# A change to a kernel

A Trainium2 kernel in raw Bass. Each change is traced through the code before it is run; then its result is given, and at the end why.

## The inputs

From the reference program:

~~~python
kernel_name = 'mk_gnn_preln_d1_gnn_r8_3833f6'
~~~

The reference program's inputs, by name, type and shape:

~~~text
x: float32 [12500, 160]
src: int32 [200000]
dst: int32 [200000]
edge_attr_4: float32 [200000, 4]
edge_attr_64: float32 [200000, 64]
node_vec1: float32 [12500, 1]
L0_gnn_lin1_ws: float32 [64, 64]
L0_gnn_lin1_wv: float32 [32, 32]
L0_gnn_fc_w1: float32 [64, 64]
L0_gnn_fc_w2: float32 [64, 224]
L0_gnn_sc_ws: float32 [64, 96]
L0_gnn_sc_wv: float32 [32, 32]
L0_gnn_lin2_ws: float32 [96, 96]
L0_gnn_lin2_wv: float32 [128, 32]
~~~

## The kernel

This version passes the check below.

~~~python
import math
from contextlib import ExitStack
import concourse.bass as bass
from concourse import mybir
F32 = mybir.dt.float32
I32 = mybir.dt.int32
ALU = mybir.AluOpType
ACT = mybir.ActivationFunctionType
AX = mybir.AxisListType
P = 128
NODES, EDGES, FEAT = 12500, 200000, 160
NS, NV, HID, WNUM = 64, 32, 64, 224
VEC = 3 * NV
OUTS = 96
NODE_TILES = -(-NODES // P)
NODES_PAD = NODE_TILES * P
GROUP = 7
NODE_ITERS = NODE_TILES // (2 * GROUP)
assert NODE_ITERS * 2 * GROUP == NODE_TILES
TILES_W = 3
SLOTS = 64
STEP_TILES = 2 * TILES_W
PAIRS = STEP_TILES // 2
STEPS = -(-EDGES // (STEP_TILES * P))
STEPS += STEPS % 2
ITERS = STEPS // 2
TILES = (STEPS + 1) * STEP_TILES
WINDOWS = 2 * (STEPS + 1)
ACC_COLS = NODES_PAD + SLOTS
PASSES = -(-NODES // SLOTS)
M_C, M_A, M_B, M_D, M_F, MSG = 0, 96, 160, 224, 320, 416
W_AB, W_C, W_F, W_D = 0, 128, 160, 192
TURNED_AT = (0, 192, 96)
HALF = 160
BANK = 512
SC_S = 1.0 / math.sqrt(64.0)
SC_V = 1.0 / math.sqrt(32.0)
LIN2 = 0.25 / math.sqrt(HID)
LIN2_S = LIN2 / math.sqrt(96.0)
LIN2_V = LIN2 / math.sqrt(128.0)
def build(nc, x, a_t, src_t, dst_t, ea_t, es_t, lin1_ws, lin1_wv, fc_w1, fc_w2, sc_ws, sc_wv,
          lin2_ws, lin2_wv, y):
    table = nc.dram_tensor("h_table", (NODES_PAD, FEAT), F32, kind="Internal").ap()
    ctx = ExitStack()
    with ctx:
        def sb(name, shape, dt=F32):
            return ctx.enter_context(nc.sbuf_tensor(name, shape, dt))
        k = dict(
            ident=sb("ident", [P, P]), iota=sb("iota", [P, SLOTS]),
            wv=sb("wv", [P, 5, OUTS]), ws=sb("ws", [P, 3, OUTS]),
            fc1=sb("fc1", [P, P]), fc2=sb("fc2", [P, WNUM]),
            l1s=sb("l1s", [NS, NS]), l1v=sb("l1v", [VEC, VEC]),
            scs=sb("scs", [NS, OUTS]), scv=sb("scv", [VEC, OUTS]),
            a=sb("a", [P, NODE_TILES]),
            src=sb("src_sb", [P, TILES], I32), ea=sb("ea", [P, TILES, 4]),
            rel=sb("rel", [P, TILES]),
            base=sb("base", [1, 2 + WINDOWS], I32), span=sb("span", [1, 1], I32),
            acc=sb("acc", [OUTS, 2, ACC_COLS]),
        )
        setup(nc, k, a_t, src_t, dst_t, ea_t, lin1_ws, lin1_wv, fc_w1, fc_w2, sc_ws, sc_wv,
              lin2_ws, lin2_wv)
        node_stage(nc, k, x, table)
        with ExitStack() as inner:
            bufs = edge_buffers(nc, inner)
            edge_pass(nc, k, bufs, table, es_t, "first")
            further_passes(nc, k, bufs, table, es_t)
        finish_stage(nc, k, x, y)
def setup(nc, k, a_t, src_t, dst_t, ea_t, lin1_ws, lin1_wv, fc_w1, fc_w2, sc_ws, sc_wv,
          lin2_ws, lin2_wv):
    chunks = [(c, min(P, WINDOWS - c)) for c in range(0, WINDOWS, P)]
    nch = len(chunks)
    with ExitStack() as ctx:
        def sb(name, shape, dt=F32):
            return ctx.enter_context(nc.sbuf_tensor(name, shape, dt))
        def sem(name):
            return ctx.enter_context(nc.semaphore(name))
        dst_i = sb("dst_i", [P, TILES], I32)
        least = sb("least", [P, WINDOWS])
        most = sb("most", [P, WINDOWS])
        ends = sb("ends", [P, 2, nch])
        width = sb("width", [P, 2])
        diag = sb("diag", [P, nch, P])
        base_all = sb("base_all", [P, WINDOWS])
        ones = sb("ones", [P, P])
        turned = [ctx.enter_context(nc.psum_tensor(f"turned{n}", [P, nch, P], F32)) for n in range(2)]
        spread = ctx.enter_context(nc.psum_tensor("spread", [P, 2 * BANK], F32))
        s_zero = sem("zeroed")
        s_ident = sem("ident_ready")
        s_w = sem("weights_in")
        s_dst = sem("dst_in")
        s_tab = sem("tables_in")
        s_ends = sem("window_ends_ready")
        s_turned = sem("ends_turned")
        s_diag = sem("diag_ready")
        s_spread = sem("bases_spread")
        s_width = sem("width_ready")
        s_wturned = sem("width_turned")
        s_chain = sem("vector_chain")
        block = ctx.enter_context(nc.Block())
        loads = []
        @block.sync
        def _(sp):
            sp.dma_start(dst_i[:, :], dst_t).then_inc(s_dst, 16)
            sp.wait_ge(s_zero, 4)
            wv, ws = k["wv"], k["ws"]
            to = [
                (k["fc1"][0:64, 0:64], fc_w1), (k["fc1"][64:128, 64:128], fc_w1),
                (k["fc2"][0:64, :], fc_w2), (k["fc2"][64:128, :], fc_w2),
                (k["l1s"][:, :], lin1_ws), (k["scs"][:, :], sc_ws),
                (ws[64:128, 0, :], lin2_ws[0:64, :]),
                (ws[32:64, 1, :], lin2_ws[64:96, :]), (ws[32:64, 2, :], lin2_ws[64:96, :]),
                (ws[64:96, 2, :], lin2_ws[64:96, :]),
            ]
            for c in range(3):
                d = slice(NV * c, NV * c + NV)
                to += [(k["l1v"][d, d], lin1_wv), (k["scv"][d, d], sc_wv)]
                to += [(wv[0:64, c, d], lin2_wv[0:64, :])]
                o1, o2 = [n for n in range(3) if n != c]
                to += [(wv[64:96, c, NV * o2:NV * o2 + NV], lin2_wv[96:128, :]),
                       (wv[96:128, c, NV * o1:NV * o1 + NV], lin2_wv[96:128, :])]
            to += [(wv[0:32, 3, 32:64], lin2_wv[64:96, :]), (wv[32:64, 3, 64:96], lin2_wv[64:96, :]),
                   (wv[64:96, 4, 0:32], lin2_wv[64:96, :])]
            for dst, of in to:
                sp.dma_start(dst, of).then_inc(s_w, 16)
            loads.append(len(to))
            sp.wait_ge(s_tab, 48)
        @block.scalar
        def _(act):
            act.dma_start(k["src"][:, :], src_t).then_inc(s_tab, 16)
            act.dma_start(k["ea"][:, :, :], ea_t).then_inc(s_tab, 16)
            act.dma_start(k["a"][:, :], a_t).then_inc(s_tab, 16)
        @block.gpsimd
        def _(pool):
            pool.memset(k["ident"][:, :], 0.0).then_inc(s_ident, 1)
            pool.wait_ge(s_ident, 1)
            pool.affine_select(out=k["ident"][:, :], in_=k["ident"][:, :], compare_op=ALU.not_equal,
                               fill=1.0, base=0, pattern=[[-1, P]], channel_multiplier=1)\
                .then_inc(s_ident, 1)
            pool.iota(k["iota"][:, :], pattern=[[1, SLOTS]], base=0, channel_multiplier=0,
                      allow_small_or_imprecise_dtypes=True).then_inc(s_ident, 1)
            pool.memset(ones[:, :], 1.0).then_inc(s_ident, 1)
            pool.memset(k["acc"][:, :, NODES_PAD:ACC_COLS], 0.0).then_inc(s_ident, 1)
        @block.vector
        def _(dve):
            for t in ("wv", "ws"):
                dve.memset(k[t][:, :, :], 0.0).then_inc(s_zero, 1)
            dve.memset(k["fc1"][:, :], 0.0).then_inc(s_zero, 1)
            dve.memset(k["l1v"][:, :], 0.0)
            dve.memset(k["scv"][:, :], 0.0).then_inc(s_zero, 1)
            dve.memset(ends[:, :, :], 0.0).then_inc(s_chain, 1)
            dve.wait_ge(s_dst, 16)
            dve.tensor_copy(k["rel"][:, :], dst_i[:, :]).then_inc(s_chain, 1)
            dve.wait_ge(s_chain, 2)
            by_window = k["rel"][:, :].rearrange("p (w t) -> p w t", t=TILES_W)
            dve.tensor_reduce(least[:, :], by_window, axis=AX.X, op=ALU.min).then_inc(s_ends, 1)
            dve.tensor_reduce(most[:, :], by_window, axis=AX.X, op=ALU.max).then_inc(s_ends, 1)
            dve.wait_ge(s_turned, 2)
            for n, op in ((0, ALU.min), (1, ALU.max)):
                for j, (_, m) in enumerate(chunks):
                    dve.tensor_reduce(ends[0:m, n, j:j + 1], turned[n][0:m, j, :], axis=AX.X, op=op)\
                       .then_inc(s_chain, 1)
            dve.wait_ge(s_chain, 2 + 2 * nch)
            dve.wait_ge(s_ident, 3)
            for j in range(nch):
                last = dve.tensor_scalar(diag[:, j, :], k["ident"][:, :], ends[:, 0, j:j + 1], None, ALU.mult)
                last.then_inc(s_diag, 1)
            dve.tensor_sub(ends[:, 1, :], ends[:, 1, :], ends[:, 0, :]).then_inc(s_chain, 1)
            dve.wait_ge(s_chain, 3 + 2 * nch)
            dve.tensor_reduce(width[:, 0:1], ends[:, 1, :], axis=AX.X, op=ALU.max).then_inc(s_width, 1)
            dve.wait_ge(s_spread, 1)
            dve.tensor_copy(base_all[:, :], spread[:, 0:WINDOWS]).then_inc(s_chain, 1)
            dve.memset(k["base"][:, 0:2], NODES_PAD)
            dve.wait_ge(s_chain, 4 + 2 * nch)
            dve.tensor_copy(k["base"][:, 2:2 + WINDOWS], base_all[0:1, :])
            dve.tensor_tensor(by_window, by_window,
                              base_all[:, :].unsqueeze(2).broadcast_to([P, WINDOWS, TILES_W]),
                              ALU.subtract)
            dve.wait_ge(s_wturned, 1)
            dve.tensor_reduce(width[0:1, 1:2], spread[0:1, 2 * BANK - P:2 * BANK], axis=AX.X, op=ALU.max)\
               .then_inc(s_chain, 1)
            dve.wait_ge(s_chain, 5 + 2 * nch)
            dve.tensor_copy(k["span"][:, :], width[0:1, 1:2])
            dve.wait_ge(s_w, 16 * loads[0])
            dve.tensor_scalar_mul(k["l1s"][:, :], k["l1s"][:, :], SC_S)
            dve.tensor_scalar_mul(k["l1v"][:, :], k["l1v"][:, :], SC_V)
            dve.tensor_scalar_mul(k["scs"][:, :], k["scs"][:, :], SC_S)
            dve.tensor_scalar_mul(k["scv"][:, :], k["scv"][:, :], SC_V)
            wv, ws = k["wv"], k["ws"]
            dve.tensor_scalar_mul(ws[:, :, :], ws[:, :, :], LIN2_S).then_inc(s_chain, 1)
            dve.tensor_scalar_mul(wv[:, :, :], wv[:, :, :], LIN2_V).then_inc(s_chain, 1)
            dve.wait_ge(s_chain, 7 + 2 * nch)
            dve.tensor_scalar_mul(ws[32:64, 1:3, :], ws[32:64, 1:3, :], 1.0 / math.sqrt(3.0))
            dve.tensor_scalar_mul(ws[64:96, 2, :], ws[64:96, 2, :], 1.0 / math.sqrt(3.0))
            half = 1.0 / math.sqrt(2.0)
            for c in range(3):
                o1, o2 = [n for n in range(3) if n != c]
                for row, d, i in ((64, o1, o2), (96, o2, o1)):
                    w = wv[row:row + 32, c, NV * i:NV * i + NV]
                    plus = (d, c) == ((i + 1) % 3, (i + 2) % 3)
                    dve.tensor_scalar_mul(w, w, half if plus else -half)
        @block.tensor
        def _(pe):
            pe.wait_ge(s_ident, 2)
            for n, ends_of in enumerate((least, most)):
                pe.wait_ge(s_ends, n + 1)
                for j, (c, m) in enumerate(chunks):
                    last = pe.transpose(turned[n][0:m, j, :], ends_of[:, c:c + m], k["ident"][:, :])
                last.then_inc(s_turned, 1)
            pe.wait_ge(s_ident, 4)
            pe.wait_ge(s_diag, nch)
            for j, (c, m) in enumerate(chunks):
                last = pe.matmul(spread[:, c:c + m], ones[:, :], diag[:, j, 0:m], start=True, stop=True)
            last.then_inc(s_spread, 1)
            pe.wait_ge(s_width, 1)
            pe.wait_ge(s_chain, 4 + 2 * nch)
            pe.transpose(spread[0:1, 2 * BANK - P:2 * BANK], width[:, 0:1], k["ident"][:, :])\
              .then_inc(s_wturned, 1)
def node_stage(nc, k, x, table):
    TURN = 2 * GROUP
    x_v = x.rearrange("(t p) f -> p t f", p=P)
    table_v = table.rearrange("(t p) f -> p t f", p=P)
    with ExitStack() as ctx:
        def sb(name, shape, dt=F32):
            return ctx.enter_context(nc.sbuf_tensor(name, shape, dt))
        def sem(name):
            return ctx.enter_context(nc.semaphore(name))
        def pb(name):
            return ctx.enter_context(nc.psum_tensor(name, [P, BANK], F32))
        xin = sb("xin", [P, TURN, FEAT])
        stats = sb("stats", [P, TURN, 6])
        mv = sb("mv", [P, TURN, 2])
        std = sb("std", [P, TURN])
        rstd = sb("rstd", [P, TURN])
        shift = sb("shift", [P, TURN])
        h = sb("h", [P, TURN, FEAT])
        hts = sb("hts", [NS, 2, P])
        htv = sb("htv", [VEC, 2, P])
        rows = sb("rows", [P, TURN, FEAT])
        ps_t = [pb(f"node_turned{n}") for n in range(2)]
        ps_r = [pb(f"node_rows{n}") for n in range(2)]
        ps_s = [pb(f"node_self{n}") for n in range(2)]
        x_in = [sem(f"x_in{g}") for g in range(2)]
        stats_ok = sem("stats_ready")
        stats_seen = sem("stats_seen")
        mv_ok = sem("mean_var_ready")
        var_ok = sem("var_ready")
        std_ok = sem("std_ready")
        rstd_ok = sem("rstd_ready")
        shift_ok = sem("shift_ready")
        h_ok = sem("h_ready")
        turned = sem("h_turned")
        ht_ok = sem("hT_ready")
        lin_ok = sem("linear1_done")
        rows_ok = sem("rows_ready")
        self_ok = sem("self_kept")
        out_done = [sem(f"rows_out{g}") for g in range(2)]
        block = ctx.enter_context(nc.Block())
        def load(sp, turn, g):
            sp.dma_start(xin[:, g * GROUP:(g + 1) * GROUP, :],
                         x_v[:, bass.ds(turn * TURN + g * GROUP, GROUP), :]).then_inc(x_in[g], 16)
        @block.sync
        def _(sp):
            for g in range(2):
                load(sp, 0, g)
            with sp.Fori(0, NODE_ITERS - 1) as i:
                for g in range(2):
                    sp.wait_ge(h_ok, i * TURN + (g + 1) * GROUP)
                    load(sp, i + 1, g)
        @block.gpsimd
        def _(pool):
            with pool.Fori(0, NODE_ITERS) as i:
                for g in range(2):
                    pool.wait_ge(rows_ok, i * TURN + (g + 1) * GROUP)
                    pool.dma_start(table_v[:, bass.ds(i * TURN + g * GROUP, GROUP), :],
                                   rows[:, g * GROUP:(g + 1) * GROUP, :]).then_inc(out_done[g], 16)
            for g in range(2):
                pool.wait_ge(out_done[g], 16 * NODE_ITERS)
        @block.vector
        def _(dve):
            with dve.Fori(0, NODE_ITERS) as i:
                for g in range(2):
                    grp = slice(g * GROUP, (g + 1) * GROUP)
                    dve.wait_ge(x_in[g], 16 * i + 16)
                    for t in range(g * GROUP, (g + 1) * GROUP):
                        dve.bn_stats(stats[:, t, :], xin[:, t, :]).then_inc(stats_ok, 1)
                    dve.wait_ge(stats_ok, i * TURN + (g + 1) * GROUP)
                    dve.sem_inc(stats_seen, 1)
                    for t in range(g * GROUP, (g + 1) * GROUP):
                        dve.bn_aggr(mv[:, t, :], stats[:, t, :]).then_inc(mv_ok, 1)
                    dve.wait_ge(mv_ok, i * TURN + (g + 1) * GROUP)
                    dve.tensor_scalar_add(std[:, grp], mv[:, grp, 1], 1e-5).then_inc(var_ok, 1)
                for g in range(2):
                    grp = slice(g * GROUP, (g + 1) * GROUP)
                    dve.wait_ge(std_ok, 2 * i + g + 1)
                    dve.reciprocal(rstd[:, grp], std[:, grp]).then_inc(rstd_ok, 1)
                    dve.wait_ge(rstd_ok, 2 * i + g + 1)
                    dve.scalar_tensor_tensor(out=shift[:, grp], in0=mv[:, grp, 0], scalar=-1.0,
                                             in1=rstd[:, grp], op0=ALU.mult, op1=ALU.mult)\
                       .then_inc(shift_ok, 1)
                def row(t):
                    dve.wait_ge(lin_ok, i * TURN + t + 1)
                    dve.tensor_scalar(rows[:, t, :], ps_r[t % 2][:, 0:FEAT],
                                      k["a"][:, bass.ds(i * TURN + t, 1)], None, ALU.mult)\
                       .then_inc(rows_ok, 1)
                for t in range(TURN):
                    dve.wait_ge(turned, i * TURN + t + 1)
                    dve.tensor_copy(hts[:, t % 2, :], ps_t[t % 2][0:NS, 0:P])
                    dve.tensor_copy(htv[:, t % 2, :], ps_t[t % 2][0:VEC, P:2 * P]).then_inc(ht_ok, 1)
                    if t:
                        row(t - 1)
                row(TURN - 1)
                dve.wait_ge(out_done[0], 16 * i + 16)
                dve.wait_ge(out_done[1], 16 * i + 16)
        @block.scalar
        def _(act):
            with act.Fori(0, NODE_ITERS) as i:
                for g in range(2):
                    grp = slice(g * GROUP, (g + 1) * GROUP)
                    act.wait_ge(var_ok, 2 * i + g + 1)
                    act.activation(std[:, grp], std[:, grp], ACT.Sqrt).then_inc(std_ok, 1)
                def keep(t):
                    act.wait_ge(lin_ok, i * TURN + t + 1)
                    act.activation(k["acc"][:, :, bass.ds((i * TURN + t) * P, P)],
                                   ps_s[t % 2][0:OUTS, 0:2 * P].rearrange("p (a n) -> p a n", a=2),
                                   ACT.Copy).then_inc(self_ok, 1)
                for t in range(TURN):
                    if t % GROUP == 0:
                        act.wait_ge(shift_ok, 2 * i + t // GROUP + 1)
                    act.activation(h[:, t, :], xin[:, t, :], ACT.Relu, bias=shift[:, t:t + 1],
                                   scale=rstd[:, t:t + 1]).then_inc(h_ok, 1)
                    if t >= 2:
                        keep(t - 2)
                keep(TURN - 2)
                keep(TURN - 1)
        @block.tensor
        def _(pe):
            with pe.Fori(0, NODE_ITERS) as i:
                def turn(t):
                    pe.wait_ge(h_ok, i * TURN + t + 1)
                    pe.transpose(ps_t[t % 2][0:VEC, P:2 * P], h[:, t, NS:FEAT], k["ident"][:, :])
                    pe.transpose(ps_t[t % 2][0:NS, 0:P], h[:, t, 0:NS], k["ident"][:, :])\
                      .then_inc(turned, 1)
                turn(0)
                for t in range(TURN):
                    if t + 1 < TURN:
                        turn(t + 1)
                    pe.wait_ge(ht_ok, i * TURN + t + 1)
                    if t >= 2:
                        pe.wait_ge(rows_ok, i * TURN + t - 1)
                        pe.wait_ge(self_ok, i * TURN + t - 1)
                    hs, hv = hts[:, t % 2, :], htv[:, t % 2, :]
                    pe.matmul(ps_r[t % 2][:, 0:NS], hs, k["l1s"][:, :], start=True, stop=True)
                    pe.matmul(ps_r[t % 2][:, NS:FEAT], hv, k["l1v"][:, :], start=True, stop=True)
                    pe.matmul(ps_s[t % 2][0:OUTS, 0:P], k["scv"][:, :], hv, start=True, stop=True)
                    pe.matmul(ps_s[t % 2][0:OUTS, P:2 * P], k["scs"][:, :], hs, start=True, stop=True)\
                      .then_inc(lin_ok, 1)
                pe.wait_ge(rows_ok, i * TURN + TURN)
                pe.wait_ge(self_ok, i * TURN + TURN)
def edge_buffers(nc, ctx):
    def sb(name, shape, dt=F32):
        return ctx.enter_context(nc.sbuf_tensor(name, shape, dt))
    def pb(name, banks=1):
        return ctx.enter_context(nc.psum_tensor(name, [P, banks * BANK], F32))
    def sem(name):
        return ctx.enter_context(nc.semaphore(name))
    return dict(
        idx=sb("idx", [P, 2, STEP_TILES], I32),
        rows=sb("gathered", [P, 2, STEP_TILES, FEAT]),
        est=sb("edge_scalars", [P, 2, PAIRS * P]),
        hid=sb("hidden", [P, 2, PAIRS * P]),
        hot=sb("onehot", [P, STEP_TILES, SLOTS]),
        s=sb("weighted_onehot", [P, 2, STEP_TILES, 4, SLOTS]),
        msg=sb("messages", [P, 2, 2, MSG]),
        sums=sb("sums", [P, 2, 2 * HALF]),
        turned=sb("sums_turned", [P, 2, 3, P]),
        zeros=sb("zeros", [P, 3 * P]),
        w_ps=pb("weights_ps", 4), sum_ps=[pb("sums_ps_a"), pb("sums_ps_b")],
        ht_ps=pb("hidden_or_turned_ps"), out_ps=pb("out_ps"),
        zeroed=sem("zeros_ready"), primed=sem("pipeline_primed"),
        est_in=[sem(f"edge_scalars_in{u}") for u in range(2)],
        idx_ok=sem("indices_ready"), gathers_begun=sem("gathers_begun"),
        rows_in=[sem(f"rows_gathered{u}") for u in range(2)],
        hid_mm=sem("hidden_product_done"), hid_ok=sem("hidden_ready"),
        w_mm=sem("weights_done"),
        hot_ok=sem("onehot_ready"), s_ok=sem("weighted_onehot_ready"),
        msg_ok=sem("messages_ready"),
        sum_mm=sem("window_summed"), sum_ok=sem("sums_copied"),
        turn_mm=sem("sums_turned_ps"), turn_ok=sem("sums_turned_copied"),
        out_mm=sem("linear2_done"), out_added=sem("window_added"),
    )
EDGE_SEMS = ("zeroed", "primed", "est_in", "idx_ok", "gathers_begun", "rows_in", "hid_mm", "hid_ok", "w_mm", "hot_ok",
             "s_ok", "msg_ok", "sum_mm", "sum_ok", "turn_mm", "turn_ok", "out_mm", "out_added")
def edge_pass(nc, k, b, table, es_t, name):
    with ExitStack() as ctx:
        block = ctx.enter_context(nc.Block(name=f"edges_{name}"))
        def load_scalars(sp, step, u):
            sp.dma_start(b["est"][:, u, :], es_t[bass.ds(step, 1), :, :].rearrange("s p e -> p (s e)"))\
              .then_inc(b["est_in"][u], 16)
        @block.sync
        def _(sp):
            for u in range(2):
                load_scalars(sp, u, u)
            with sp.Fori(0, ITERS - 1) as i:
                for u in range(2):
                    sp.wait_ge(b["hid_mm"], 2 * i + u + 1)
                    load_scalars(sp, 2 * i + 2 + u, u)
            sp.wait_ge(b["hid_mm"], STEPS - 1)
            load_scalars(sp, STEPS, 0)
            sp.wait_ge(b["est_in"][0], 16 * (ITERS + 1))
        @block.gpsimd
        def _(pool):
            pool.memset(b["zeros"][:, :], 0.0).then_inc(b["zeroed"], 1)
            def gather(step, u, nth):
                pool.tensor_copy(b["idx"][:, u, :], k["src"][:, bass.ds(step * STEP_TILES, STEP_TILES)])\
                    .then_inc(b["idx_ok"], 1)
                pool.wait_ge(b["idx_ok"], nth)
                pool.sem_inc(b["gathers_begun"], 1)
                for t in range(STEP_TILES):
                    pool.indirect_dma_start(
                        b["rows"][:, u, t, :], None, table[:, :],
                        bass.IndirectOffsetOnAxis(ap=b["idx"][:, u, t:t + 1], axis=0))\
                        .then_inc(b["rows_in"][u], 16)
            for u in range(2):
                gather(u, u, u + 1)
            with pool.Fori(0, ITERS - 1) as i:
                for u in range(2):
                    pool.wait_ge(b["msg_ok"], (2 * i + u) * PAIRS + PAIRS)
                    gather(2 * i + 2 + u, u, 2 * i + u + 3)
        @block.scalar
        def _(act):
            def hidden(u, n):
                act.wait_ge(b["hid_mm"], n)
                act.activation(b["hid"][:, u, :], b["ht_ps"][:, 0:PAIRS * P], ACT.Silu,
                               scale=1.0 / math.sqrt(64.0)).then_inc(b["hid_ok"], 1)
            def copy_sums(half, window):
                act.wait_ge(b["sum_mm"], window + 1)
                act.activation(b["sums"][:, half, :], b["sum_ps"][half][:, 0:2 * HALF], ACT.Copy)\
                   .then_inc(b["sum_ok"], 1)
            def copy_turned(half, flush):
                act.wait_ge(b["turn_mm"], flush)
                act.activation(b["turned"][:, half, :, :],
                               b["ht_ps"][:, 0:3 * P].rearrange("p (a n) -> p a n", a=3), ACT.Copy)\
                   .then_inc(b["turn_ok"], 1)
            act.wait_ge(b["zeroed"], 1)
            act.activation(b["turned"][:, 0, :, :],
                           b["zeros"][:, :].rearrange("p (a n) -> p a n", a=3), ACT.Copy)\
               .then_inc(b["primed"], 1)
            act.activation(b["sums"][:, 1, :], b["zeros"][:, 0:2 * HALF], ACT.Copy)\
               .then_inc(b["sum_ok"], 1)
            hidden(0, 1)
            with act.Fori(0, ITERS) as i:
                for u in range(2):
                    step = 2 * i + u
                    copy_turned(1, 2 * step + 1)
                    hidden(1 - u, step + 2)
                    copy_sums(0, 2 * step)
                    copy_turned(0, 2 * step + 2)
                    copy_sums(1, 2 * step + 1)
            copy_turned(1, 2 * STEPS + 1)
        @block.vector
        def _(dve):
            def onehots(step, u, nth):
                dve.tensor_tensor(
                    b["hot"][:, :, :],
                    k["iota"][:, :].unsqueeze(1).broadcast_to([P, STEP_TILES, SLOTS]),
                    k["rel"][:, bass.ds(step * STEP_TILES, STEP_TILES)].unsqueeze(2)
                    .broadcast_to([P, STEP_TILES, SLOTS]), ALU.is_equal).then_inc(b["hot_ok"], 1)
                dve.wait_ge(b["hot_ok"], nth)
                dve.tensor_tensor(
                    b["s"][:, u, :, :, :],
                    b["hot"][:, :, :].unsqueeze(2).broadcast_to([P, STEP_TILES, 4, SLOTS]),
                    k["ea"][:, bass.ds(step * STEP_TILES, STEP_TILES), :].unsqueeze(3)
                    .broadcast_to([P, STEP_TILES, 4, SLOTS]), ALU.mult).then_inc(b["s_ok"], 1)
            def messages(u, p, slot, pair):
                dve.wait_ge(b["w_mm"], pair + 1)
                m = b["msg"][:, slot, :, :]
                w = b["w_ps"][:, 2 * slot * BANK:(2 * slot + 2) * BANK].rearrange("p (t c) -> p t c", t=2)
                g = b["rows"][:, u, 2 * p:2 * p + 2, :]
                dve.tensor_tensor(
                    m[:, :, M_A:M_A + 2 * NS].rearrange("p t (k c) -> p t k c", k=2),
                    w[:, :, W_AB:W_AB + 2 * NS].rearrange("p t (k c) -> p t k c", k=2),
                    g[:, :, 0:NS].unsqueeze(2).broadcast_to([P, 2, 2, NS]), ALU.mult)
                for at, of in ((M_C, W_C), (M_D, W_D), (M_F, W_F)):
                    last = dve.tensor_tensor(
                        m[:, :, at:at + VEC].rearrange("p t (k c) -> p t k c", k=3),
                        w[:, :, of:of + NV].unsqueeze(2).broadcast_to([P, 2, 3, NV]),
                        g[:, :, NS:FEAT].rearrange("p t (k c) -> p t k c", k=3), ALU.mult)
                last.then_inc(b["msg_ok"], 1)
            def add(flush, base):
                dve.wait_ge(b["out_mm"], flush + 1)
                a = k["acc"][:, :, bass.ds(base, SLOTS)]
                dve.tensor_tensor(a, a, b["out_ps"][0:OUTS, 0:2 * SLOTS].rearrange("p (a n) -> p a n", a=2),
                                  ALU.add).then_inc(b["out_added"], 1)
            def bases(first, n):
                return nc.values_load_multi_w_load_instructions(
                    k["base"][0:1, bass.ds(first, n)], engines=(mybir.EngineType.DVE,), min_val=0,
                    max_val=NODES_PAD, skip_runtime_bounds_check_because="least dst, or the pad")[1]
            onehots(0, 0, 1)
            with dve.Fori(0, ITERS) as i:
                at = bases(4 * i, 4)
                for u in range(2):
                    step = 2 * i + u
                    dve.wait_ge(b["rows_in"][u], (i + 1) * 16 * STEP_TILES)
                    messages(u, 0, (PAIRS * u) % 2, PAIRS * step)
                    add(2 * step, at[2 * u])
                    messages(u, 1, (PAIRS * u + 1) % 2, PAIRS * step + 1)
                    dve.wait_ge(b["s_ok"], step + 1)
                    onehots(step + 1, 1 - u, step + 2)
                    messages(u, 2, (PAIRS * u + 2) % 2, PAIRS * step + 2)
                    add(2 * step + 1, at[2 * u + 1])
            at = bases(2 * STEPS, 2)
            add(2 * STEPS, at[0])
            add(2 * STEPS + 1, at[1])
        @block.tensor
        def _(pe):
            def hidden(u, nth):
                pe.wait_ge(b["est_in"][u], 16 * nth)
                pe.matmul(b["ht_ps"][:, 0:PAIRS * P], k["fc1"][:, :], b["est"][:, u, :],
                          start=True, stop=True).then_inc(b["hid_mm"], 1)
            def weights(u, p, slot):
                for t in range(2):
                    half = slice(64 * t, 64 * t + 64)
                    last = pe.matmul(b["w_ps"][:, (2 * slot + t) * BANK:(2 * slot + t) * BANK + WNUM],
                                     b["hid"][half, u, p * P:(p + 1) * P], k["fc2"][half, :],
                                     start=True, stop=True)
                last.then_inc(b["w_mm"], 1)
            def sum_tile(u, t, slot):
                first, end = t % TILES_W == 0, t % TILES_W == TILES_W - 1
                ps = b["sum_ps"][t // TILES_W]
                m = b["msg"][:, slot, t % 2, :]
                s0, sx, sy, sz = (b["s"][:, u, t, c, :] for c in range(4))
                dxz_fy = m[:, M_D:M_D + 6 * NV].rearrange("p (k c) -> p k c", c=2 * NV)[:, :, 0:NV]
                lo, hi = ps[0:64, :], ps[64:128, :]
                for out, lhs, rhs, start, stop in (
                    (lo[:, HALF:2 * HALF], s0, m[:, M_C:M_C + HALF], first, end),
                    (hi[:, HALF + NV:2 * HALF], sz, m[:, M_B:M_B + P], first, end),
                    (lo[:, 0:NS], sx, m[:, M_B:M_B + NS], False, end),
                    (hi[:, 0:NS], sy, m[:, M_B:M_B + NS], False, end),
                    (lo[:, NS:HALF], sx, m[:, M_D + NV:M_D + 4 * NV], False, end),
                    (hi[:, NS:HALF], sy, dxz_fy, False, end),
                    (hi[:, HALF:HALF + NV], sz, m[:, M_F + 2 * NV:MSG], False, end),
                ):
                    last = pe.matmul(out, lhs, rhs, start=start, stop=stop, skip_group_check=True)
                return last
            def turn(half):
                sums = b["sums"][:, half, :]
                for n, c in enumerate(TURNED_AT):
                    last = pe.transpose(b["ht_ps"][:, n * P:(n + 1) * P], sums[:, c:c + P], k["ident"][:, :])
                last.then_inc(b["turn_mm"], 1)
            def linear2(half):
                t = b["turned"][:, half, :, :]
                lo, hi = slice(0, SLOTS), slice(SLOTS, P)
                wv, ws = k["wv"], k["ws"]
                vec = [(wv[:, 0, :], t[:, 0, lo]), (wv[:, 1, :], t[:, 0, hi]), (wv[:, 3, :], t[:, 1, lo]),
                       (wv[:, 2, :], t[:, 1, hi]), (wv[:, 4, :], t[:, 2, lo])]
                sca = [(ws[:, 0, :], t[:, 1, lo]), (ws[:, 1, :], t[:, 2, lo]), (ws[:, 2, :], t[:, 2, hi])]
                for n, (w, r) in enumerate(vec):
                    pe.matmul(b["out_ps"][0:OUTS, lo], w, r, start=n == 0, stop=n == len(vec) - 1)
                for n, (w, r) in enumerate(sca):
                    last = pe.matmul(b["out_ps"][0:OUTS, hi], w, r, start=n == 0, stop=n == len(sca) - 1)
                last.then_inc(b["out_mm"], 1)
            hidden(0, 1)
            pe.wait_ge(b["primed"], 1)
            linear2(0)
            pe.wait_ge(b["hid_ok"], 1)
            weights(0, 0, 0)
            weights(0, 1, 1)
            pe.wait_ge(b["s_ok"], 1)
            with pe.Fori(0, ITERS) as i:
                for u in range(2):
                    step = 2 * i + u
                    even = (PAIRS * u) % 2
                    pe.wait_ge(b["msg_ok"], PAIRS * step + 1)
                    sum_tile(u, 0, even)
                    pe.wait_ge(b["sum_ok"], 2 * step + 1)
                    turn(1)
                    sum_tile(u, 1, even)
                    weights(u, 2, even)
                    pe.wait_ge(b["turn_ok"], 2 * step + 1)
                    hidden(1 - u, i + 1 + u)
                    pe.wait_ge(b["msg_ok"], PAIRS * step + 2)
                    sum_tile(u, 2, 1 - even).then_inc(b["sum_mm"], 1)
                    pe.wait_ge(b["out_added"], 2 * step + 1)
                    linear2(1)
                    sum_tile(u, 3, 1 - even)
                    pe.wait_ge(b["hid_ok"], step + 2)
                    weights(1 - u, 0, 1 - even)
                    pe.wait_ge(b["sum_ok"], 2 * step + 2)
                    turn(0)
                    pe.wait_ge(b["msg_ok"], PAIRS * step + 3)
                    sum_tile(u, 4, even)
                    sum_tile(u, 5, even).then_inc(b["sum_mm"], 1)
                    weights(1 - u, 1, even)
                    pe.wait_ge(b["turn_ok"], 2 * step + 2)
                    pe.wait_ge(b["out_added"], 2 * step + 2)
                    linear2(0)
            pe.wait_ge(b["sum_ok"], 2 * STEPS + 1)
            turn(1)
            pe.wait_ge(b["turn_ok"], 2 * STEPS + 1)
            pe.wait_ge(b["out_added"], 2 * STEPS + 1)
            linear2(1)
def further_passes(nc, k, b, table, es_t):
    widest = nc.values_load(k["span"][0:1, 0:1], min_val=0, max_val=NODES - 1,
                            skip_runtime_bounds_check_because="a difference of two dst")
    with nc.If(widest >= SLOTS):
        with nc.Fori(1, PASSES) as n:
            with nc.If(widest >= n * SLOTS):
                with ExitStack() as ctx:
                    block = ctx.enter_context(nc.Block(name="move_windows"))
                    @block.vector
                    def _(dve):
                        dve.tensor_scalar_add(k["rel"][:, :], k["rel"][:, :], -float(SLOTS))
                        dve.tensor_scalar(k["base"][:, :], k["base"][:, :], float(SLOTS), float(NODES_PAD),
                                          ALU.add, ALU.min)
                    @block.gpsimd
                    def _(pool):
                        for name in EDGE_SEMS:
                            sems = b[name] if isinstance(b[name], list) else [b[name]]
                            for s in sems:
                                pool.sem_clear(s)
                edge_pass(nc, k, b, table, es_t, "further")
def finish_stage(nc, k, x, y):
    TURN = 2 * GROUP
    x_v = x.rearrange("(t p) f -> p t f", p=P)
    y_v = y.rearrange("(t p) f -> p t f", p=P)
    with ExitStack() as ctx:
        def sb(name, shape, dt=F32):
            return ctx.enter_context(nc.sbuf_tensor(name, shape, dt))
        def sem(name):
            return ctx.enter_context(nc.semaphore(name))
        xin = sb("x_again", [P, TURN, FEAT])
        part = sb("acc_part", [OUTS, 2, 2, P])
        sig = sb("sigmoid", [P, 2, OUTS])
        gated = sb("gated", [P, 2, FEAT])
        out = sb("out_rows", [P, TURN, FEAT])
        ps = [ctx.enter_context(nc.psum_tensor(f"pre_ps{n}", [P, BANK], F32)) for n in range(2)]
        x_in = [sem(f"x_again_in{g}") for g in range(2)]
        part_ok = sem("part_ready")
        pre_ok = sem("pre_ready")
        sig_ok = sem("sigmoid_ready")
        gated_ok = sem("gated_ready")
        rows_ok = sem("out_rows_ready")
        out_done = [sem(f"out_done{g}") for g in range(2)]
        block = ctx.enter_context(nc.Block())
        def load(sp, turn, g):
            sp.dma_start(xin[:, g * GROUP:(g + 1) * GROUP, :],
                         x_v[:, bass.ds(turn * TURN + g * GROUP, GROUP), :]).then_inc(x_in[g], 16)
        @block.sync
        def _(sp):
            for g in range(2):
                load(sp, 0, g)
            with sp.Fori(0, NODE_ITERS - 1) as i:
                for g in range(2):
                    sp.wait_ge(rows_ok, i * TURN + (g + 1) * GROUP)
                    load(sp, i + 1, g)
        @block.gpsimd
        def _(pool):
            with pool.Fori(0, NODE_ITERS) as i:
                for g in range(2):
                    pool.wait_ge(rows_ok, i * TURN + (g + 1) * GROUP)
                    pool.dma_start(y_v[:, bass.ds(i * TURN + g * GROUP, GROUP), :],
                                   out[:, g * GROUP:(g + 1) * GROUP, :]).then_inc(out_done[g], 16)
            for g in range(2):
                pool.wait_ge(out_done[g], 16 * NODE_ITERS)
        @block.scalar
        def _(act):
            with act.Fori(0, NODE_ITERS) as i:
                def part_of(t):
                    act.activation(part[:, t % 2, :, :], k["acc"][:, :, bass.ds((i * TURN + t) * P, P)],
                                   ACT.Copy).then_inc(part_ok, 1)
                part_of(0)
                for t in range(TURN):
                    if t + 1 < TURN:
                        if t >= 1:
                            act.wait_ge(pre_ok, i * TURN + t)
                        part_of(t + 1)
                    act.wait_ge(pre_ok, i * TURN + t + 1)
                    if t >= 2:
                        act.wait_ge(gated_ok, i * TURN + t - 1)
                    act.activation(sig[:, t % 2, :], ps[t % 2][:, OUTS:2 * OUTS], ACT.Sigmoid,
                                   scale=k["a"][:, bass.ds(i * TURN + t, 1)]).then_inc(sig_ok, 1)
                act.wait_ge(gated_ok, i * TURN + TURN)
        @block.tensor
        def _(pe):
            with pe.Fori(0, NODE_ITERS) as i:
                for t in range(TURN):
                    pe.wait_ge(part_ok, i * TURN + t + 1)
                    if t >= 2:
                        pe.wait_ge(gated_ok, i * TURN + t - 1)
                    for n in range(2):
                        last = pe.transpose(ps[t % 2][:, n * OUTS:(n + 1) * OUTS], part[:, t % 2, n, :],
                                            k["ident"][0:OUTS, 0:OUTS])
                    last.then_inc(pre_ok, 1)
                pe.wait_ge(gated_ok, i * TURN + TURN)
        @block.vector
        def _(dve):
            with dve.Fori(0, NODE_ITERS) as i:
                for t in range(TURN):
                    if t % GROUP == 0:
                        dve.wait_ge(x_in[t // GROUP], 16 * i + 16)
                    a = k["a"][:, bass.ds(i * TURN + t, 1)]
                    dve.wait_ge(sig_ok, i * TURN + t + 1)
                    dve.scalar_tensor_tensor(out=gated[:, t % 2, 0:NS], in0=ps[t % 2][:, OUTS:OUTS + NS],
                                             scalar=a, in1=sig[:, t % 2, 0:NS], op0=ALU.mult, op1=ALU.mult)
                    dve.scalar_tensor_tensor(
                        out=gated[:, t % 2, NS:FEAT].rearrange("p (i c) -> p i c", i=3),
                        in0=ps[t % 2][:, 0:VEC].rearrange("p (i c) -> p i c", i=3), scalar=a,
                        in1=sig[:, t % 2, NS:OUTS].unsqueeze(1).broadcast_to([P, 3, NV]),
                        op0=ALU.mult, op1=ALU.mult).then_inc(gated_ok, 1)
                    dve.wait_ge(gated_ok, i * TURN + t + 1)
                    dve.tensor_add(out[:, t, :], gated[:, t % 2, :], xin[:, t, :]).then_inc(rows_ok, 1)
                dve.wait_ge(out_done[0], 16 * i + 16)
                dve.wait_ge(out_done[1], 16 * i + 16)
def kernel(x, src, dst, edge_attr_4, edge_attr_64, node_vec1, L0_gnn_lin1_ws, L0_gnn_lin1_wv,
           L0_gnn_fc_w1, L0_gnn_fc_w2, L0_gnn_sc_ws, L0_gnn_sc_wv, L0_gnn_lin2_ws, L0_gnn_lin2_wv):
    import numpy as np
    import concourse.bacc as bacc
    from concourse.bass_utils import run_bass_kernel_spmd
    x = np.asarray(x)
    nodes = np.zeros((NODES_PAD, FEAT), np.float32)
    nodes[:NODES, :NS] = x[:, :NS]
    nodes[:NODES, NS:] = x[:, NS:].reshape(NODES, NV, 3).transpose(0, 2, 1).reshape(NODES, VEC)
    attr = np.zeros((NODES_PAD,), np.float32)
    attr[:NODES] = np.asarray(node_vec1)[:, 0]
    more = TILES * P - EDGES
    tiled = lambda v: np.ascontiguousarray(v.reshape(TILES, P).T)
    scalars = np.zeros((STEPS + 1, PAIRS, 2, P, NS), np.float32)
    scalars.reshape(-1, NS)[:EDGES] = np.asarray(edge_attr_64)
    ea = np.pad(np.asarray(edge_attr_4), ((0, more), (0, 0)))
    arrays = dict(
        x=nodes, node_attr=np.ascontiguousarray(attr.reshape(NODE_TILES, P).T),
        src=tiled(np.pad(np.asarray(src), (0, more))),
        dst=tiled(np.pad(np.asarray(dst), (0, more), mode="edge")),
        edge_attr=np.ascontiguousarray(ea.reshape(TILES, P, 4).transpose(1, 0, 2)),
        edge_scalars=np.ascontiguousarray(scalars.transpose(0, 2, 4, 1, 3).reshape(STEPS + 1, P, PAIRS * P)),
        lin1_ws=L0_gnn_lin1_ws, lin1_wv=L0_gnn_lin1_wv, fc_w1=L0_gnn_fc_w1, fc_w2=L0_gnn_fc_w2,
        sc_ws=L0_gnn_sc_ws, sc_wv=L0_gnn_sc_wv, lin2_ws=L0_gnn_lin2_ws, lin2_wv=L0_gnn_lin2_wv)
    arrays = {f"in_{n}": np.ascontiguousarray(v) for n, v in arrays.items()}
    nc = bacc.Bacc("TRN2", target_bir_lowering=False, num_devices=1)
    args = [nc.dram_tensor(n, v.shape, mybir.dt.from_np(v.dtype), kind="ExternalInput").ap()
            for n, v in arrays.items()]
    args.append(nc.dram_tensor("y", (NODES_PAD, FEAT), F32, kind="ExternalOutput").ap())
    build(nc, *args)
    got = np.asarray(run_bass_kernel_spmd(nc, [arrays], core_ids=[0]).results[0]["y"])[:NODES]
    out = np.empty((NODES, FEAT), np.float32)
    out[:, :NS] = got[:, :NS]
    out[:, NS:] = got[:, NS:].reshape(NODES, 3, NV).transpose(0, 2, 1).reshape(NODES, VEC)
    return out
~~~

## The check

Each version is built for the chip and then run in the instruction-level simulator with its race detector on. The run must end, and the outputs must be finite and agree with the reference within bounds. A version can fail by a data race, a semaphore race, a deadlock, NaN or inf, wrong values, a read of memory that it has not written, or a refusal by the build. The simulator fills memory that was never written with NaN and refuses most reads of bytes that still belong to an earlier tile.

## Change 1, to the kernel above

~~~diff
--- before.py
+++ after.py
@@ -426,6 +426,8 @@
                 for u in range(2):
                     pool.wait_ge(b["msg_ok"], (2 * i + u) * PAIRS + PAIRS)
                     gather(2 * i + 2 + u, u, 2 * i + u + 3)
+            for u in range(2):
+                pool.wait_ge(b["rows_in"][u], ITERS * 16 * STEP_TILES)
         @block.scalar
         def _(act):
             def hidden(u, n):
@@ -600,20 +602,25 @@
             pe.wait_ge(b["out_added"], 2 * STEPS + 1)
             linear2(1)
 def further_passes(nc, k, b, table, es_t):
-    widest = nc.values_load(k["span"][0:1, 0:1], min_val=0, max_val=NODES - 1,
-                            skip_runtime_bounds_check_because="a difference of two dst")
-    with nc.If(widest >= SLOTS):
-        with nc.Fori(1, PASSES) as n:
-            with nc.If(widest >= n * SLOTS):
+    def widest():
+        return nc.values_load(k["span"][0:1, 0:1], min_val=0, max_val=NODES - 1,
+                              skip_runtime_bounds_check_because="a difference of two dst")
+    with nc.If(widest() >= SLOTS):
+        with nc.Fori(1, PASSES):
+            with nc.If(widest() >= SLOTS):
+                nc.all_engine_barrier()
                 with ExitStack() as ctx:
                     block = ctx.enter_context(nc.Block(name="move_windows"))
                     @block.vector
                     def _(dve):
                         dve.tensor_scalar_add(k["rel"][:, :], k["rel"][:, :], -float(SLOTS))
+                        dve.tensor_scalar_add(k["span"][:, :], k["span"][:, :], -float(SLOTS))
                         dve.tensor_scalar(k["base"][:, :], k["base"][:, :], float(SLOTS), float(NODES_PAD),
                                           ALU.add, ALU.min)
                     @block.gpsimd
                     def _(pool):
+                        for s in b["rows_in"]:
+                            pool.dma_reset(range(s.num, s.num + 1))
                         for name in EDGE_SEMS:
                             sems = b[name] if isinstance(b[name], list) else [b[name]]
                             for s in sems:
@@ -717,6 +724,10 @@
     import concourse.bacc as bacc
     from concourse.bass_utils import run_bass_kernel_spmd
     x = np.asarray(x)
+    order = np.arange(EDGES)
+    order[1500*128:1501*128], order[1507*128:1508*128] = order[1507*128:1508*128].copy(), order[1500*128:1501*128].copy()
+    order[1200*128:1201*128], order[1204*128:1205*128] = order[1204*128:1205*128].copy(), order[1200*128:1201*128].copy()
+    src, dst, edge_attr_4, edge_attr_64 = (np.asarray(v)[order] for v in (src, dst, edge_attr_4, edge_attr_64))
     nodes = np.zeros((NODES_PAD, FEAT), np.float32)
     nodes[:NODES, :NS] = x[:, :NS]
     nodes[:NODES, NS:] = x[:, NS:].reshape(NODES, NV, 3).transpose(0, 2, 1).reshape(NODES, VEC)
~~~

### Trace

1. The hunks in order.
   - `edge_pass`, gpsimd: two waits on `rows_in[u]` for `ITERS * 16 * STEP_TILES` after the gather loop.
   - `further_passes`: `widest` becomes a function that loads `span` again at each use. The inner test becomes `>= SLOTS`, and an all-engine barrier follows it.
   - `move_windows`, vector: an added subtraction of 64 from `span` (int32, [1,1]).
   - `move_windows`, gpsimd: `pool.dma_reset` over the two `rows_in` semaphores, ahead of the clears.
   - `kernel`: a permutation swaps edge tiles 1500 with 1507 and 1200 with 1204, in all four edge arrays.

2. Sizes. 200000/768 gives 261 steps, rounded up to 262, so `ITERS` = 131, `TILES` = 263·6 = 1578 and `WINDOWS` = 526. There are 1562.5 tiles of real edges, so all four swapped tiles hold real edges. The permutation swaps equal slices, with copies taken on the right side. The same `order` is applied to src, dst and both attributes, so the sum per node is unchanged apart from rounding order.

3. Does the permutation make the further pass run? The one-pass design points to sorted dst. At the average of 16 edges per node, one tile would cover about 8 nodes. Window 500 (tiles 1500–1502) now holds 1507, 1501 and 1502, at that average about 56 nodes. Window 502 (1506–1508) holds 1506, 1500 and 1508, at that average about 9·8 = 72 nodes. At that average window 400 spans about 32 and window 401 about 48. So at that average `span` is about 72, which is at least 64, and at least one further pass is expected. That path must now be traced as live code.

4. Pool's added wait. Each u receives 6 gathers up front and 6 in each of `ITERS - 1` = 130 trips, so 131·6·16 = 12576. The wait asks for 131·16·6 = 12576. It can be met exactly, and it is the value DVE also reaches at `(i + 1) * 16 * STEP_TILES` with i = 130. Pool's last gather waits for `msg_ok` of (2·129+1)·3+3 = 780, which DVE produces without needing anything later from pool. No cycle arises.

5. Loop control by hand. For a `span` of 72, the outer test loads 72 and enters. At n=1, 72 ≥ 64 enters; `span` becomes 8 and pass 2 runs. At n=2, for that value, 8 ≥ 64 is false, and it stays false to n=195. The old test was `widest >= n * SLOTS` on a fixed value; the new one subtracts 64 per pass. Both admit floor(span/64) passes. `span` is reduced only when at least 64, so it never goes below `min_val=0`.

6. Can DVE write `span` while another engine is still loading it? The loads feed the inner `If`, and `nc.all_engine_barrier()` stands after that test and before the block. Each engine needs its loaded value to branch before reaching the barrier. The next load comes after `edge_pass`, past the ends of both blocks. The first write of `span`, in setup, already reaches its readers through block ends. The pair is ordered.

7. New DVE operand. `tensor_scalar_add` on an int32 SBUF element computes in fp32; the Trainium skill's Vector page says integers are exact below 2^24. 72−64 = 8 is exact. The neighbouring writes touch `rel` and `base`, which are different tensors, so no read-after-write exists among the three instructions.

8. The clears. Could a pool clear meet a wait or an increment still in flight from the first pass? Engine increments precede the ends of the engines' blocks. For the DMA semaphores, sync waits for `est_in[0]` at 16·132. `est_in[1]` receives 131 loads, and PE's `hidden(1, i + 1)` waits for 16·131 at i=130. `rows_in` is waited for by DVE and now by pool. Every DMA increment is therefore observed in full before the barrier. The skill's DMA page states that only the full count means all the data landed, and these are full counts.

9. Is `dma_reset` on `rows_in` safe? Both semaphores have just been waited for on the same queue, and no gather is outstanding. `sem_clear` follows on the same engine, and the next gather comes after the block ends. `est_in` gets only a clear; its DMAs are issued by sync rather than pool. The Trainium skill does not say what a reset requires. The skill's rule of a DMA semaphore at 0 on first use is met for both.

10. Does pass 2 restart consistently? The dictionary holds `zeroed`, `primed`, `est_in`, `idx_ok`, `gathers_begun`, `rows_in`, `hid_mm`, `hid_ok`, `w_mm`, `hot_ok`, `s_ok`, `msg_ok`, `sum_mm`, `sum_ok`, `turn_mm`, `turn_ok`, `out_mm` and `out_added`. `EDGE_SEMS` names all of them. Loop counters start from 0 again, so the first waits (`idx_ok` 1, `hid_mm` 1, `msg_ok` 1) match cleared semaphores. `zeros` is rewritten before `zeroed`, and ACT again primes `turned[0]` and `sums[1]`.

11. PSUM in pass 2. `sum_tile` opens each half with a start matmul on `first`: `lo` for partitions 0–63, `hi` for 64–127. The skill's PSUM page says this clears the whole bank on those quadrants, so the later `False` matmuls overwrite. Leftover bits of pass 1 are gone. `w_ps`, `ht_ps` and `out_ps` use start or a transpose.

12. Values in pass 2. `rel` falls by 64, so entries 64..127 become 0..63 and all others are negative or match no slot. `base` rises by 64 and is capped at 12544. A window near the end, with base 12476, goes to 12540 and touches columns up to 12603, below `ACC_COLS` = 12608. The first two bases stay at 12544, the pad. DVE adds are serial, each waiting for its `out_mm`, so overlapping windows sum correctly and no edge is counted twice.

13. Base loads in pass 2 are DVE register loads of bytes that DVE wrote in `move_windows`; the end of that block separates them. The last loads use index 2·262 = 524, two entries, inside 528.

14. Weighing. Counts, clears, window arithmetic and bounds all close. The riskiest new access is the write of `span` against every engine's load, closed by `nc.all_engine_barrier()`. What remains is the behaviour of `dma_reset` and of the plain clear on `est_in`, on which no printed line shows a fault. The forecast is a pass.

Verdict before the run: it passes the check (chance of passing: 70 in 100).

### Result

The version passed the check.

## Why change 1 passed

A near version deadlocked:

~~~text
DeadlockException: Deadlock detected!
simulate(): machine quiescent with 34 timeline(s) still parked — deadlock:
  The program has branches, so an instruction said to be still to come may never run.
  Core 0: PL is stuck at I-1693 (DMACopy, kernel.py:419): it waits for descriptor-ring space: Sem136 is 864 and must be >= 13440.
  Core 0: PE is stuck at I-1989 (Matmult, kernel.py:543): messages_ready (Sem142
~~~

From that version to this one:

~~~diff
--- before.py
+++ after.py
@@ -427,4 +427,6 @@
                     pool.wait_ge(b["msg_ok"], (2 * i + u) * PAIRS + PAIRS)
                     gather(2 * i + 2 + u, u, 2 * i + u + 3)
+            for u in range(2):
+                pool.wait_ge(b["rows_in"][u], ITERS * 16 * STEP_TILES)
         @block.scalar
         def _(act):
@@ -601,9 +603,11 @@
             linear2(1)
 def further_passes(nc, k, b, table, es_t):
-    widest = nc.values_load(k["span"][0:1, 0:1], min_val=0, max_val=NODES - 1,
-                            skip_runtime_bounds_check_because="a difference of two dst")
-    with nc.If(widest >= SLOTS):
-        with nc.Fori(1, PASSES) as n:
-            with nc.If(widest >= n * SLOTS):
+    def widest():
+        return nc.values_load(k["span"][0:1, 0:1], min_val=0, max_val=NODES - 1,
+                              skip_runtime_bounds_check_because="a difference of two dst")
+    with nc.If(widest() >= SLOTS):
+        with nc.Fori(1, PASSES):
+            with nc.If(widest() >= SLOTS):
+                nc.all_engine_barrier()
                 with ExitStack() as ctx:
                     block = ctx.enter_context(nc.Block(name="move_windows"))
@@ -611,8 +615,11 @@
                     def _(dve):
                         dve.tensor_scalar_add(k["rel"][:, :], k["rel"][:, :], -float(SLOTS))
+                        dve.tensor_scalar_add(k["span"][:, :], k["span"][:, :], -float(SLOTS))
                         dve.tensor_scalar(k["base"][:, :], k["base"][:, :], float(SLOTS), float(NODES_PAD),
                                           ALU.add, ALU.min)
                     @block.gpsimd
                     def _(pool):
+                        for s in b["rows_in"]:
+                            pool.dma_reset(range(s.num, s.num + 1))
                         for name in EDGE_SEMS:
                             sems = b[name] if isinstance(b[name], list) else [b[name]]
~~~

The place most likely to break is the reuse of the `rows_in` semaphores in a further pass. Pool's `indirect_dma_start` calls need descriptor-ring space, and the message shows that space being judged by a semaphore count: "Sem136 is 864 and must be >= 13440".

One pass adds 131·6·16 = 12576 to each `rows_in[u]`, and 12576 + 864 = 13440. The near version set the semaphore to 0 with `pool.sem_clear(s)`, while the ring accounting evidently kept the first pass's total. Nine groups on that one semaphore into the second pass (9·96 = 864), Pool therefore asked for a count that its own stalled gathers could never supply. Sem136 is likely one of the `rows_in` pair. PE, parked on `messages_ready`, likely waits downstream, since DVE needs those rows.

Here `pool.dma_reset(range(s.num, s.num + 1))` runs for both before the clears, so accounting and semaphore restart together. The added `pool.wait_ge(b["rows_in"][u], ITERS * 16 * STEP_TILES)` makes Pool see every gather landed before the reset.

The deciding rule, that ring space is counted on the semaphore across a clear, comes from the message. The near run differs in several places at once, so the reset alone, without the wait, is not run.

On a chip. No chip run of this version is shown, and a pass in the simulator leaves that open.

The trace in hindsight. The trace reached the pass without the main reason: steps 8 and 9 asked whether the clear and reset are safe, never what a clear without the reset does to ring space. Step 14 ranked the `span` write as riskiest, while the near run died on a gather. Recounted: 12576, 780, `est_in` 132 and 131 loads, 12603 below 12608, entries 524 and 525 of 528. Step 9's open doubt about `dma_reset` is settled in the simulator: it serves the purpose. The clear of `est_in` without a reset also passed there. The second pass expected in step 3 is supported by 13440, which exceeds one pass's 12576. Step 9 rested on a guess about the reset.

To carry over. When a change clears and reuses a semaphore that Pool-issued indirect DMAs increment, check that the descriptor-ring accounting tied to it is reset as well, after every earlier gather has been waited for; a required count equal to the old total plus the new one shows that it was not.
